# Expert hidden layer: the fp32 ReLU copy moved from the Scalar engine to the Vector engine, with a new semaphore and a looser reuse wait

A Trainium2 kernel in raw Bass, reviewed for correctness before it was run.

## The reference

~~~python
import numpy as np
import jax
import jax.numpy as jnp
def _softmax(x, axis=-1):
    return jax.nn.softmax(x, axis=axis)
def _gelu(x):
    return jax.nn.gelu(x, approximate=True)
def _silu(x):
    return jax.nn.silu(x)
def _sigmoid(x):
    return jax.nn.sigmoid(x)
def _layernorm(x, axis=-1, eps=1e-05):
    m = jnp.mean(x, axis=axis, keepdims=True)
    v = jnp.var(x, axis=axis, keepdims=True)
    return (x - m) / jnp.sqrt(v + eps)
def _scatter_add(tgt, idx, src, axis=0):
    return tgt.at[idx].add(src)
def _segment_sum(src, seg, n):
    return jax.ops.segment_sum(src, seg, n)
kernel_name = 'mk_adaln_attn_ffn_d1_seqx_r4_7b1700'
def setup_inputs(seed: int=0):
    np.random.seed(seed)
    _w = jnp.asarray
    def _rec_inputs():
        import jax
        import jax.numpy as jnp
        _rk = jax.random.key(seed)
        x = -0.0003929 + 0.9999 * jax.random.normal(jax.random.fold_in(_rk, 1), (64, 64, 256), jnp.float32)
        _lenS = 64 - jax.random.randint(jax.random.fold_in(_rk, 7), (64,), 0, max(1, 64 // 4) + 1, jnp.int32)
        _lenS2 = 64 - jax.random.randint(jax.random.fold_in(_rk, 8), (64,), 0, max(1, 64 // 4) + 1, jnp.int32)
        itok_B_0_2 = jax.random.randint(jax.random.fold_in(_rk, 11), (64,), 0, 3, jnp.int32)
        return (x, itok_B_0_2)
    x, itok_B_0_2 = _rec_inputs()
    def _L0_cond_setup():
        import jax, jax.numpy as jnp
        import numpy as np
        D_MODEL = 256
        D_FF = 1024
        N_EXPERTS = 5
        BATCH = 8
        SEQ = 512
        def _gated_ffn(x, wi0, wi1, wo):
            g = jax.nn.gelu(x @ wi0, approximate=True)
            l = x @ wi1
            return g * l @ wo
        key = jax.random.key(seed)
        ks = jax.random.split(key, 12)
        s = 0.02
        inp = {'hidden_states': jax.random.normal(ks[0], (BATCH, SEQ, D_MODEL), jnp.float32), 'type_label': jax.random.randint(ks[1], (BATCH,), 0, N_EXPERTS, jnp.int32), 'Wi0': jax.random.normal(ks[2], (N_EXPERTS, D_MODEL, D_FF), jnp.float32) * s, 'Wi1': jax.random.normal(ks[3], (N_EXPERTS, D_MODEL, D_FF), jnp.float32) * s, 'Wo': jax.random.normal(ks[4], (N_EXPERTS, D_FF, D_MODEL), jnp.float32) * s, 'sWi0': jax.random.normal(ks[5], (D_MODEL, D_FF), jnp.float32) * s, 'sWi1': jax.random.normal(ks[6], (D_MODEL, D_FF), jnp.float32) * s, 'sWo': jax.random.normal(ks[7], (D_FF, D_MODEL), jnp.float32) * s, 'g0': jax.random.normal(ks[8], (2 * D_MODEL, D_MODEL), jnp.float32) * s, 'g1': jax.random.normal(ks[9], (D_MODEL, 2), jnp.float32) * s}
        return inp
    _L0_cond_all = _L0_cond_setup()
    _L0_cond_in = {k: v for k, v in _L0_cond_all.items() if k in ('Wi0', 'Wi1', 'Wo', 'sWi0', 'sWi1', 'sWo', 'g0', 'g1')}
    del _L0_cond_all
    def _L0_attn_setup():
        import jax, jax.numpy as jnp
        import numpy as np
        import math
        HIDDEN = 256
        HEADS = 16
        HEAD_DIM = HIDDEN // HEADS
        B, S = (2, 512)
        def _xavier(key, shape):
            fan_in, fan_out = (shape[1], shape[0])
            limit = math.sqrt(6.0 / (fan_in + fan_out))
            return jax.random.uniform(key, shape, jnp.float32, -limit, limit)
        key = jax.random.key(seed)
        ks = jax.random.split(key, 5)
        x = jax.random.normal(ks[0], (B, S, HIDDEN), jnp.float32)
        Wq = _xavier(ks[1], (HIDDEN, HIDDEN))
        Wk = _xavier(ks[2], (HIDDEN, HIDDEN))
        Wv = _xavier(ks[3], (HIDDEN, HIDDEN))
        Wo = _xavier(ks[4], (HIDDEN, HIDDEN))
        bq = jnp.zeros((HIDDEN,), jnp.float32)
        bk = jnp.zeros((HIDDEN,), jnp.float32)
        bv = jnp.zeros((HIDDEN,), jnp.float32)
        bo = jnp.zeros((HIDDEN,), jnp.float32)
        return {'x': x, 'Wq': Wq, 'bq': bq, 'Wk': Wk, 'bk': bk, 'Wv': Wv, 'bv': bv, 'Wo': Wo, 'bo': bo}
    _L0_attn_all = _L0_attn_setup()
    _L0_attn_in = {k: v for k, v in _L0_attn_all.items() if k in ('Wq', 'bq', 'Wk', 'bk', 'Wv', 'bv', 'Wo', 'bo')}
    del _L0_attn_all
    def _L0_cond2_setup():
        import jax, jax.numpy as jnp
        import numpy as np
        B, S, D, F, E = (8, 256, 256, 1024, 4)
        def _dense(x, wi, wo):
            return jax.nn.relu(x @ wi) @ wo
        key = jax.random.key(seed)
        ks = jax.random.split(key, 10)
        scale = 0.02
        return {'hidden_states': jax.random.normal(ks[0], (B, S, D), jnp.float32), 'type_idx': jax.random.randint(ks[1], (B,), 0, 3, jnp.int32), 'expert_wi': jax.random.normal(ks[2], (E, D, F), jnp.float32) * scale, 'expert_wo': jax.random.normal(ks[3], (E, F, D), jnp.float32) * scale, 'share_wi': jax.random.normal(ks[4], (3, D, F), jnp.float32) * scale, 'share_wo': jax.random.normal(ks[5], (3, F, D), jnp.float32) * scale, 'gate_vecs': jnp.array([[0.22, 0.22, 0.2, 0.2], [0.2, 0.22, 0.22, 0.2], [0.2, 0.2, 0.22, 0.22]], jnp.float32), 'gate_w1': jax.random.normal(ks[6], (4 * D, D), jnp.float32) * scale, 'gate_w2': jax.random.normal(ks[7], (D, 4), jnp.float32) * scale}
    _L0_cond2_all = _L0_cond2_setup()
    _L0_cond2_in = {k: v for k, v in _L0_cond2_all.items() if k in ('expert_wi', 'expert_wo', 'share_wi', 'share_wo', 'gate_vecs', 'gate_w1', 'gate_w2')}
    del _L0_cond2_all
    def _L0_ffn_setup():
        import jax, jax.numpy as jnp
        import numpy as np
        N_EMBD = 256
        N_EXPERTS = 8
        TOP_K = 2
        CAPACITY_FACTOR = 1.25
        key = jax.random.key(seed)
        ks = jax.random.split(key, 8)
        B, T, C, E, H = (8, 512, N_EMBD, N_EXPERTS, 4 * N_EMBD)
        w = lambda k, shape: jax.random.normal(k, shape, jnp.float32) * 0.02
        return {'x': jax.random.normal(ks[0], (B, T, C), jnp.float32), 'rW1': w(ks[1], (C, H)), 'rb1': jnp.zeros((H,), jnp.float32), 'rW2': w(ks[2], (H, H)), 'rb2': jnp.zeros((H,), jnp.float32), 'rW3': w(ks[3], (H, E)), 'rb3': jnp.zeros((E,), jnp.float32), 'eW1': w(ks[4], (E, C, H)), 'eb1': jnp.zeros((E, H), jnp.float32), 'eW2': w(ks[5], (E, H, C)), 'eb2': jnp.zeros((E, C), jnp.float32)}
    _L0_ffn_all = _L0_ffn_setup()
    _L0_ffn_in = {k: v for k, v in _L0_ffn_all.items() if k in ('rW1', 'rb1', 'rW2', 'rb2', 'rW3', 'rb3', 'eW1', 'eb1', 'eW2', 'eb2')}
    del _L0_ffn_all
    return {'x': x, 'itok_B_0_2': itok_B_0_2, 'L0_cond_Wi0': _L0_cond_in['Wi0'], 'L0_cond_Wi1': _L0_cond_in['Wi1'], 'L0_cond_Wo': _L0_cond_in['Wo'], 'L0_cond_sWi0': _L0_cond_in['sWi0'], 'L0_cond_sWi1': _L0_cond_in['sWi1'], 'L0_cond_sWo': _L0_cond_in['sWo'], 'L0_cond_g0': _L0_cond_in['g0'], 'L0_cond_g1': _L0_cond_in['g1'], 'L0_attn_Wq': _L0_attn_in['Wq'], 'L0_attn_bq': _L0_attn_in['bq'], 'L0_attn_Wk': _L0_attn_in['Wk'], 'L0_attn_bk': _L0_attn_in['bk'], 'L0_attn_Wv': _L0_attn_in['Wv'], 'L0_attn_bv': _L0_attn_in['bv'], 'L0_attn_Wo': _L0_attn_in['Wo'], 'L0_attn_bo': _L0_attn_in['bo'], 'L0_cond2_expert_wi': _L0_cond2_in['expert_wi'], 'L0_cond2_expert_wo': _L0_cond2_in['expert_wo'], 'L0_cond2_share_wi': _L0_cond2_in['share_wi'], 'L0_cond2_share_wo': _L0_cond2_in['share_wo'], 'L0_cond2_gate_vecs': _L0_cond2_in['gate_vecs'], 'L0_cond2_gate_w1': _L0_cond2_in['gate_w1'], 'L0_cond2_gate_w2': _L0_cond2_in['gate_w2'], 'L0_ffn_rW1': _L0_ffn_in['rW1'], 'L0_ffn_rb1': _L0_ffn_in['rb1'], 'L0_ffn_rW2': _L0_ffn_in['rW2'], 'L0_ffn_rb2': _L0_ffn_in['rb2'], 'L0_ffn_rW3': _L0_ffn_in['rW3'], 'L0_ffn_rb3': _L0_ffn_in['rb3'], 'L0_ffn_eW1': _L0_ffn_in['eW1'], 'L0_ffn_eb1': _L0_ffn_in['eb1'], 'L0_ffn_eW2': _L0_ffn_in['eW2'], 'L0_ffn_eb2': _L0_ffn_in['eb2']}
def reference(x, itok_B_0_2, L0_cond_Wi0, L0_cond_Wi1, L0_cond_Wo, L0_cond_sWi0, L0_cond_sWi1, L0_cond_sWo, L0_cond_g0, L0_cond_g1, L0_attn_Wq, L0_attn_bq, L0_attn_Wk, L0_attn_bk, L0_attn_Wv, L0_attn_bv, L0_attn_Wo, L0_attn_bo, L0_cond2_expert_wi, L0_cond2_expert_wo, L0_cond2_share_wi, L0_cond2_share_wo, L0_cond2_gate_vecs, L0_cond2_gate_w1, L0_cond2_gate_w2, L0_ffn_rW1, L0_ffn_rb1, L0_ffn_rW2, L0_ffn_rb2, L0_ffn_rW3, L0_ffn_rb3, L0_ffn_eW1, L0_ffn_eb1, L0_ffn_eW2, L0_ffn_eb2):
    import jax
    import jax.numpy as jnp
    def _L0_cond_ref(hidden_states, type_label, Wi0, Wi1, Wo, sWi0, sWi1, sWo, g0, g1):
        import jax, jax.numpy as jnp
        import numpy as np
        D_MODEL = 256
        D_FF = 1024
        N_EXPERTS = 5
        BATCH = 8
        SEQ = 512
        def _gated_ffn(x, wi0, wi1, wo):
            g = jax.nn.gelu(x @ wi0, approximate=True)
            l = x @ wi1
            return g * l @ wo
        share_out = _gated_ffn(hidden_states, sWi0, sWi1, sWo)
        wi0 = Wi0[type_label]
        wi1 = Wi1[type_label]
        wo = Wo[type_label]
        hg = jax.nn.gelu(jnp.einsum('bsd,bdf->bsf', hidden_states, wi0), approximate=True)
        hl = jnp.einsum('bsd,bdf->bsf', hidden_states, wi1)
        expert_out = jnp.einsum('bsf,bfd->bsd', hg * hl, wo)
        gate_in = jnp.concatenate([expert_out[:, 0], share_out[:, 0]], axis=-1)
        weights = jax.nn.softmax(jax.nn.relu(gate_in @ g0) @ g1, axis=-1)
        w0 = weights[:, 0][:, None, None]
        w1 = weights[:, 1][:, None, None]
        return expert_out * w0 + share_out * w1
    def _L0_attn_ref(x, Wq, bq, Wk, bk, Wv, bv, Wo, bo):
        import jax, jax.numpy as jnp
        import numpy as np
        import math
        HIDDEN = 256
        HEADS = 16
        HEAD_DIM = HIDDEN // HEADS
        B, S = (2, 512)
        def _xavier(key, shape):
            fan_in, fan_out = (shape[1], shape[0])
            limit = math.sqrt(6.0 / (fan_in + fan_out))
            return jax.random.uniform(key, shape, jnp.float32, -limit, limit)
        b, s, d = x.shape
        h, hd = (HEADS, HEAD_DIM)
        q = (x @ Wq.T + bq).reshape(b, s, h, hd).transpose(0, 2, 1, 3)
        k = (x @ Wk.T + bk).reshape(b, s, h, hd).transpose(0, 2, 1, 3)
        v = (x @ Wv.T + bv).reshape(b, s, h, hd).transpose(0, 2, 1, 3)
        scores = jnp.einsum('bhqd,bhkd->bhqk', q, k) / math.sqrt(hd)
        causal = jnp.tril(jnp.ones((s, s), bool))
        scores = jnp.where(causal, scores, -jnp.inf)
        attn = jax.nn.softmax(scores, axis=-1)
        out = jnp.einsum('bhqk,bhkd->bhqd', attn, v)
        out = out.transpose(0, 2, 1, 3).reshape(b, s, d)
        return out @ Wo.T + bo
    def _L0_cond2_ref(hidden_states, type_idx, expert_wi, expert_wo, share_wi, share_wo, gate_vecs, gate_w1, gate_w2):
        import jax, jax.numpy as jnp
        import numpy as np
        B, S, D, F, E = (8, 256, 256, 1024, 4)
        def _dense(x, wi, wo):
            return jax.nn.relu(x @ wi) @ wo
        s0 = _dense(hidden_states, share_wi[0], share_wo[0])
        s1 = _dense(hidden_states, share_wi[1], share_wo[1])
        s2 = _dense(hidden_states, share_wi[2], share_wo[2])
        idx_a = type_idx
        idx_b = type_idx + 1
        out_a = jnp.einsum('bsf,bfd->bsd', jax.nn.relu(jnp.einsum('bsd,bdf->bsf', hidden_states, expert_wi[idx_a])), expert_wo[idx_a])
        out_b = jnp.einsum('bsf,bfd->bsd', jax.nn.relu(jnp.einsum('bsd,bdf->bsf', hidden_states, expert_wi[idx_b])), expert_wo[idx_b])
        p = jax.nn.softmax(gate_vecs / 0.1, axis=-1)
        wa = p[type_idx, idx_a][:, None, None]
        wb = p[type_idx, idx_b][:, None, None]
        expert_out = out_a * wa + out_b * wb
        gi = jnp.concatenate([expert_out[:, 0], s0[:, 0], s1[:, 0], s2[:, 0]], axis=-1)
        g = jax.nn.softmax(jax.nn.relu(gi @ gate_w1) @ gate_w2, axis=-1)
        out = expert_out * g[:, 0, None, None] + s0 * g[:, 1, None, None] + s1 * g[:, 2, None, None] + s2 * g[:, 3, None, None]
        return out
    def _L0_ffn_ref(x, rW1, rb1, rW2, rb2, rW3, rb3, eW1, eb1, eW2, eb2):
        import jax, jax.numpy as jnp
        import numpy as np
        N_EMBD = 256
        N_EXPERTS = 8
        TOP_K = 2
        CAPACITY_FACTOR = 1.25
        B, T, C = x.shape
        E = rb3.shape[0]
        k = TOP_K
        capacity = int(T / E * CAPACITY_FACTOR)
        h = jax.nn.relu(x @ rW1 + rb1)
        h = jax.nn.relu(h @ rW2 + rb2)
        scales = jax.nn.softmax(h @ rW3 + rb3, axis=-1)
        topk_scales, topk_experts = jax.lax.top_k(scales, k)
        e_flat = topk_experts.reshape(B, T * k)
        onehot = jax.nn.one_hot(e_flat, E, dtype=jnp.int32)
        pos_excl = jnp.cumsum(onehot, axis=1) - onehot
        pos = jnp.take_along_axis(pos_excl, e_flat[..., None], axis=-1)[..., 0]
        keep = pos < capacity
        pos_c = jnp.where(keep, pos, capacity)
        b_idx = jnp.broadcast_to(jnp.arange(B)[:, None], (B, T * k))
        x_rep = jnp.repeat(x, k, axis=1)
        dispatched = jnp.zeros((E, B, capacity, C), x.dtype)
        dispatched = dispatched.at[e_flat, b_idx, pos_c].set(jnp.where(keep[..., None], x_rep, 0.0), mode='drop')
        hh = jax.nn.relu(jnp.einsum('ebnc,ech->ebnh', dispatched, eW1) + eb1[:, None, None, :])
        eout = jnp.einsum('ebnh,ehc->ebnc', hh, eW2) + eb2[:, None, None, :]
        gathered = eout[e_flat, b_idx, pos_c]
        gathered = jnp.where(keep[..., None], gathered, 0.0).reshape(B, T, k, C)
        out = jnp.sum(topk_scales[..., None] * gathered, axis=2)
        return out
    x = x + _L0_attn_ref(_L0_cond_ref(x, itok_B_0_2, L0_cond_Wi0, L0_cond_Wi1, L0_cond_Wo, L0_cond_sWi0, L0_cond_sWi1, L0_cond_sWo, L0_cond_g0, L0_cond_g1), L0_attn_Wq, L0_attn_bq, L0_attn_Wk, L0_attn_bk, L0_attn_Wv, L0_attn_bv, L0_attn_Wo, L0_attn_bo)
    x = x + _L0_ffn_ref(_L0_cond2_ref(x, itok_B_0_2, L0_cond2_expert_wi, L0_cond2_expert_wo, L0_cond2_share_wi, L0_cond2_share_wo, L0_cond2_gate_vecs, L0_cond2_gate_w1, L0_cond2_gate_w2), L0_ffn_rW1, L0_ffn_rb1, L0_ffn_rW2, L0_ffn_rb2, L0_ffn_rW3, L0_ffn_rb3, L0_ffn_eW1, L0_ffn_eb1, L0_ffn_eW2, L0_ffn_eb2)
    return x
_drawn_inputs = setup_inputs
def setup_inputs(seed=0):
    import zlib
    import numpy as np
    out = dict(_drawn_inputs(seed))
    spreads = {'L0_attn_bq': (0.0, 0.1),
     'L0_attn_bk': (0.0, 0.1),
     'L0_attn_bv': (0.0, 0.1),
     'L0_attn_bo': (0.0, 0.1),
     'L0_ffn_rb1': (0.0, 0.1),
     'L0_ffn_rb2': (0.0, 0.1),
     'L0_ffn_rb3': (0.0, 0.1),
     'L0_ffn_eb1': (0.0, 0.1),
     'L0_ffn_eb2': (0.0, 0.1)}
    factors = {}
    for name, (base, spread) in spreads.items():
        noise = np.random.default_rng([zlib.crc32(name.encode()), seed]).standard_normal(out[name].shape)
        drawn = base * np.exp(spread * noise) if base else spread * noise
        out[name] = jnp.asarray(drawn.astype(out[name].dtype))
    for name, factor in factors.items():
        out[name] = (out[name] * factor).astype(out[name].dtype)
    return out
~~~

## The kernel before

This version passed the check below.

Parts that the change does not touch are left out, as marked.

~~~python
import numpy as np
import concourse.bass as bass
from concourse import mybir
from contextlib import ExitStack
F32, F16, BF16, I32, U32 = (mybir.dt.float32, mybir.dt.float16, mybir.dt.bfloat16,
                            mybir.dt.int32, mybir.dt.uint32)
ALU = mybir.AluOpType
ACT = mybir.ActivationFunctionType
AX = mybir.AxisListType
ds = bass.ds
B, S, D, F = 64, 64, 256, 1024
NT = B * S
KC, FC = D // 128, F // 128
H, HD = 16, 16
TYPES, E2 = 3, 4
NE, CAP = 8, int(S / 8 * 1.25)
GB = 4
CH = GB * S
NCH = (B + TYPES * (GB - 1)) // GB
NTP = NT + CH
MAT = 2048
SLOT = 2 * MAT
NSLOT = 15
SLOTS = NE * CAP
NA = B // GB
NP = B // 2
FIRST_MOE = 31
TILES = ((0, 1, 2), (3, 4))
PER_E = B * CAP
SX, SW = 4.0, 64.0
SH = SX * SW
SO = SH * SW
SY, SA = 16.0, 16.0
SQ = SY * SA
SZ = 8.0
SR = SZ * SW
SEO, SCW = 64.0, 16.0
MASKED = -1e30
C_SHARE = (0, 1, 2)
C_EXP = 5
E_SHARE = ((3, 4), (1, 2), (13, 14))
E_EXP = 5
ATTN_W = 0
R_W1, R_W2 = 0, (3, 4, 1, 2)
MOE_W = ((13, 14), (10, 0))
ATTN_WORK = 5
FIRST_SLOTS = (3, 4, 13)
HID_SLOT = 14
SHIFT_SLOT = 14
H1_SLOT, H2_SLOT, ZSRC_SLOT = 5, 7, 9
XE_SLOT, CT_SLOT = 5, 11
UNITS = 8 * KC * 2
EBF_SLOT = 1
def build(nc, a):
    ctx = ExitStack()
    with ctx:
        def sb(name, shape, dt):
            return ctx.enter_context(nc.sbuf_tensor(name, shape, dt))
        def sem(name):
            return ctx.enter_context(nc.semaphore(name))
        def scratch(name, shape, dt):
            return nc.dram_tensor(name, shape, dt, kind="Internal").ap()
# ... lines 63 to 87 left out
        ps = ctx.enter_context(nc.psum_tensor("ps", [128, 8, 512], F32))
# ... lines 89 to 129 left out
        bv_sum = small[:, 125:127]
        h1 = region(H1_SLOT, 16384, F16).rearrange("p (f h n) -> p f h n", f=FC, h=2)
        h2 = region(H2_SLOT, 16384, F16).rearrange("p (f h n) -> p f h n", f=FC, h=2)
        zsrcs = region(ZSRC_SLOT, 16384, F32).rearrange("p (u j k n) -> p u j k n", u=2, j=4, k=KC)
        w3 = small[:, 128:192].bitcast(F16).rearrange("p (f c) -> p f c", f=FC)
        def sel(i):
            return misc[:, 4 * NE * i:4 * NE * (i + 1)].rearrange("p (t e) -> p t e", t=4)
# ... lines 137 to 144 left out
        eo = misc[:, 0:1280].bitcast(F16).rearrange("p (u h n) -> p u h n", u=5, h=2)
        ev = misc[:, 2048:2048 + 2 * D].rearrange("p (u n) -> p u n", u=2)
        piece = misc[:, 5440:6464].bitcast(F16).rearrange("p (u h n) -> p u h n", u=2, h=2)
        turn_ps = ps[:, 7, :].bitcast(F16)
# ... lines 149 to 157 left out
        ebf = [xh[:, :, :, :].rearrange("p h k n -> p (h k n)")[:, 0:B // 2 * 2 * D].rearrange("p (b c) -> p b c", b=B // 2),
               region(EBF_SLOT, B // 2 * 2 * D * 2, F16).rearrange("p (b c) -> p b c", b=B // 2)]
        x1f = [v.rearrange("p (b k n) -> p b k n", b=16, k=KC) for v in (
            wstage[:, 0, :], wstage[:, 1, :], region(MOE_W[0][0], 8192, F32), region(MOE_W[0][1], 8192, F32))]
        yo = region(XE_SLOT, B * KC * S * 4, F32).rearrange("p (t b k n) -> p t b k n", t=NP, b=2, k=KC)
        egt = misc[:, 1280:1280 + 2 * 384].rearrange("p (u n) -> p u n", u=2)
        ab = bias[:, 0:8].rearrange("p (w k) -> p w k", w=4)
        rb1, rb2 = bias[:, 8:16], bias[:, 16:24]
        eb1 = bias[:, 24:88]
        rb3 = small[:, 96:104]
        part_sum = small[:, 0:4 * NE].rearrange("p (t e) -> p t e", t=4)
        slot_row = small[:, 112:122]
        itok_i, itok_f, rank = small[0:B, 192:193].bitcast(I32), small[0:B, 193:194], small[0:B, 194:195]
        gate_vec, type_oh, cnt = small[:, 196:208], small[0:B, 208:211], small[:, 212:215]
        starts, nchunks = small[:, 216:219], small[:, 220:223]
        gsum, tmp3 = small[:, 224:227], small[:, 228:231]
        scr = misc[:, 256:512]
        ones = misc[:, 0:128]
        batch_oh = misc[0:B, 128:192]
        gate_w1 = misc[:, 4608:6656].rearrange("p (k n) -> p k n", k=4 * KC)
        gate_w2 = misc[:, 1024:1032].rearrange("p (k j) -> p k j", k=2)
        gate_w2c = misc[:, 5632:5636].rearrange("p (k j) -> p k j", k=2)
        gate_hid = misc[:, 2048:2176].rearrange("p (k n) -> p k n", k=2)
        gate_rep = misc[:, 2560:3584].rearrange("p (j k n) -> p j k n", j=4, k=2)
        gate_mx = misc[:, 2304:2368]
        T_START, T_OFFC, T_OFFE, T_POS, T_PERM = 0, 20, 40, 64, 84
        cshare_d = scratch("cshare_d", [128, KC, NTP], F32)
        cexp_d = scratch("cexp_d", [128, KC, NTP], F32)
        parts_d = scratch("parts_d", [2 * (NE - 1), 128, 2, MAT], F16)
        x1_d = scratch("x1_d", [128, B, KC, S], F32)
        src_d = [scratch(f"src{j}_d", [128, KC, NTP], F32) for j in range(4)]
        s = {n: sem(n) for n in (
            "iotas", "dve", "small_in", "bias_in", "order_oh", "order_mm", "soft_sub", "soft_exp",
            "tables", "perm", "consts",
            "w_first_in0", "w_first_in1", "w_first_in2", "w_first_hi", "w_first_lo", "w_in0", "w_in1", "w_hi", "w_ready", "x_half", "x_in0", "x_in1", "x_hi", "x_lo",
            "gw_in", "gate_mm", "gate_rdy", "gates",
            "exsh_in0", "exsh_in1", "y_make", "y_hi", "y_lo", "qk_mm", "qk_hi", "qk_lo", "kpar", "qbd_in", "sa_mm",
            "mx", "turn_mm", "shift", "st_mm", "exp", "p_lo", "pv_mm", "norm", "rs_wide", "den_out", "o_hi", "o_lo",
            "v_mm", "v_hi", "v_lo", "wo_mm", "xin_in", "xb", "x1", "x1_hi", "x1_lo", "x1_out",
            "z_in0", "z_in1", "zchain", "z_sum", "z_hi", "z_lo", "r_mm", "r_hi", "r_lo", "l_mm", "lpart",
            "w3_in", "w3",
            "oh", "pos_mm", "slot_oh", "d01", "zt_mm", "zt", "dp_mm", "xe_hi", "xe_lo", "ct_mm", "ct",
            "mw_lo", "mw_st0", "mw_st1", "mw_in0", "mw_in1", "eb2_in", "m_mm", "m_hi", "m_lo", "m_out", "ev", "eo_hi", "eo_lo", "eo_st0", "eo_st1", "eo_st2", "eo_st3", "eo_st4",
            "eo_sp0", "eo_sp1", "eo_sp2", "eo_sp3", "eo_sp4",
            "x1_in0", "x1_in1", "x1_in2", "x1_in3", "fin_mm", "fin", "fin_st", "fin_sp")}
        class FfnPass:
            def __init__(self, name, iters, n, gated, dynamic, two_experts, slots, need_w, out_d, feat, follows=None):
                self.name, self.iters, self.n, self.gated = name, iters, n, gated
                self.dynamic, self.two_experts, self.slots, self.need_w = dynamic, two_experts, slots, need_w
                self.out_d, self.feat = out_d, feat
                self.lead = 2 if gated and n == 512 else 3
                self.i0 = 0
                if follows is None:
                    self.l1, self.hi, self.h, self.l2, self.ev, self.feat_done, self.st = (
                        sem(f"{name}_{x}") for x in ("l1", "hi", "hidden", "l2", "evac", "feat", "store"))
                else:
                    self.i0 = follows.i0 + follows.iters
                    self.l1, self.hi, self.h, self.l2, self.ev, self.feat_done, self.st = (
                        follows.l1, follows.hi, follows.h, follows.l2, follows.ev, follows.feat_done, follows.st)
                if gated:
                    self.g, self.mul = sem(f"{name}_gelu"), sem(f"{name}_mul")
                self.nl2 = self.nev = 2 * (self.i0 + iters)
                self.nst = iters if two_experts else 2 * (self.i0 + iters)
            def bank(self, st, gate):
                if self.gated and self.n == 512:
                    return 2 * (st % 2) + gate, 0
                return st % 4, gate * self.n
            def fbuf(self, st):
                u = st % (1024 // self.n)
                return hidden_f32[:, u * self.n:(u + 1) * self.n]
            def gbuf(self, st):
                return gt[:, (st % 2) * 512:(st % 2) * 512 + 512] if self.n == 512 \
                    else gt[:, (st % 4) * 256:(st % 4) * 256 + 256]
        cs = FfnPass("cs", B // 16, 512, True, False, False, C_SHARE, 0, cshare_d, 1)
        ce = FfnPass("ce", NCH // 2, CH, True, True, False, C_EXP, 9, cexp_d, 0)
        es = []
        for j in range(3):
            es.append(FfnPass(f"s{j}", B // 16, 512, False, False, False, E_SHARE[j], 11 + (0, 3, 5)[j], src_d[1 + j], 1 + j,
                              es[-1] if es else None))
        ee = FfnPass("ee", NCH, CH, False, True, True, E_EXP, 24, src_d[0], 0)
        passes = [cs, ce] + es + [ee]
        def before(p):
            return {"ce": cs, "s1": es[0], "s2": es[1], "ee": es[2]}.get(p.name)
        def w16(slot, part, col, width=128):
            lo = slot * SLOT + part * MAT + col
            return arena[:, lo:lo + width]
        SPLIT = ((0, 0), (0, 1), (1, 0))
# ... lines 245 to 268 left out
        PREP = {"cs": (0, 9, 6, 1), "ce": (9, 5, 2, 4), "s0": (14, 8, 4, 1), "s1": (22, 5, 4, 2), "s2": (27, 2, 4, 4),
# ... lines 270 to 295 left out
        def _(pool):
# ... lines 297 to 312 left out
            def y_sum(c):
# ... lines 314 to 317 left out
                pool.wait_ge(s["y_make"], y_made(c) - 1)
                nc.gpsimd.tensor_tensor(ex[:, u], ex[:, u], sh[:, u], ALU.add).then_inc(s["y_make"], 1)
            def y_low(c):
                pool.wait_ge(s["y_hi"], c + 1)
# ... lines 322 to 338 left out
            for n in range(8 * (NE - 1)):
                pool.wait_ge(s["mw_lo"], n + 1)
                pool.dma_start(parts_d[n // 4, :, :, (n % 4) * 512:(n % 4 + 1) * 512], piece[:, n % 2]
                               ).then_inc(s[f"mw_st{n % 2}"], 16)
# ... lines 343 to 346 left out
            for e in range(NE):
                for t in range(5):
                    if e == NE - 2 and t == 3:
                        pool.wait_ge(s["m_out"], 2 * (NE - 1))
                        x1_back(2)
                        x1_back(3)
                    pool.wait_ge(s["eo_lo"], e * 5 + (t + 1))
                    expert_store(pool, "eo_sp", e, t, 1)
            out_stores(pool, "fin_sp", 2)
        @block.sync
        def _(sp):
# ... lines 358 to 372 left out
            def stores(p):
# ... lines 374 to 381 left out
                if p is cs:
                    x_group(0, 0, True)
                    sp.dma_start(first_stage[2], a["c_swo"]).then_inc(s["w_first_in2"], 16)
                    x_group(0, 1, True)
                    sp.dma_start(bias[:, :], a["bias"]).then_inc(s["bias_in"], 16)
                    sp.dma_start(rb3, a["rb3"].partition_broadcast(128)).then_inc(s["bias_in"], 16)
                    x_group(1, 0)
# ... lines 389 to 456 left out
            def expert_weights(e):
                if e >= 2:
                    sp.wait_ge(s["m_out"], 2 * (e - 1))
                for w in range(2):
                    slot = MOE_W[e % 2][w]
# ... lines 462 to 469 left out
            sp.wait_ge(s["xe_lo"], UNITS // 2)
            sp.dma_start(misc[:, 4608:6656], a["eb2"].partition_broadcast(128)).then_inc(s["eb2_in"], 16)
            for e in range(NE):
                for t in range(5):
                    if t == 3 and e + 2 < NE:
                        expert_weights(e + 2)
                    sp.wait_ge(s["eo_lo"], e * 5 + (t + 1))
                    expert_store(sp, "eo_st", e, t, 0)
            out_stores(sp, "fin_st", 0)
# ... lines 479 to 481 left out
        def _(pe):
# ... lines 483 to 492 left out
            def ffn(p):
# ... lines 494 to 502 left out
                if prev is not None:
                    pe.wait_ge(prev.ev, prev.nev)
                def at_chunk(i, half):
                    if not p.dynamic:
# ... lines 507 to 534 left out
                def second(i, st, place):
                    half, f = divmod(st, FC)
                    if f == 0 and not (isinstance(i, int) and i == 0):
                        pe.wait_ge(p.ev, (i + p.i0) * 2 + (half - 1))
                    if p is cs and isinstance(i, int) and i == 0 and st == 0:
                        pe.wait_ge(s["w_first_lo"], 3)
# ... lines 541 to 579 left out
            def gate(kc_in, n_out, turn, p_last):
                pe.wait_ge(s["gw_in"], 32 * turn)
                pe.wait_ge(p_last.feat_done, p_last.nst)
                pe.wait_ge(p_last.ev, p_last.nev)
                for m in range(2):
                    for k in range(kc_in):
# ... lines 586 to 841 left out
            def expert_in(e, st):
# ... lines 843 to 849 left out
                for k in range(KC):
                    for j, (wp, xp) in enumerate(SPLIT):
                        last = mm(ps[:, (e * 16 + st) % 3, 0:n], w16(MOE_W[e % 2][0], wp, k * F + f * 128),
                                  xe[:, xp, k, e * PER_E + c0:e * PER_E + c0 + n],
                                  start=(k == 0 and j == 0), stop=(k == KC - 1 and j == 2))
                last.then_inc(s["m_mm"], 1)
            def expert_out(e, st):
                half, f = divmod(st, FC)
                if f == 0 and e > 0:
                    pe.wait_ge(s["ev"], e * 5 + (-2 if half == 0 else 0))
                pe.wait_ge(s["m_lo"], e * 16 + (st + 1))
                for i_t, t in enumerate(TILES[half]):
                    for j, (hp, wp) in enumerate(SPLIT):
# ... lines 863 to 865 left out
                if f == FC - 1:
                    last.then_inc(s["m_out"], 1)
            for g in range(3):
                expert_in(0, g)
            for g in range(NE * 16):
                expert_out(*divmod(g, 16))
                if g + 3 < NE * 16:
                    expert_in(*divmod(g + 3, 16))
            pe.wait_ge(s["ev"], 5 * NE)
            def combine(q, u):
                if q > 0:
# ... lines 877 to 893 left out
        def _(act):
# ... lines 895 to 919 left out
            def ffn(p):
                def hidden(i, st):
# ... lines 922 to 927 left out
                    else:
                        fn(hid[:, st % 4, 0, 0:p.n], ps[:, bank, col:col + p.n], ACT.Relu).then_inc(p.hi, 1)
                def evacuate(i, half):
                    act.wait_ge(p.l2, (i + p.i0) * 2 + (half + 1))
                    if half == 0 and isinstance(i, int) and i == 0 and before(p) is not None:
                        act.wait_ge(before(p).st, 16 * before(p).nst)
                    if p.two_experts:
                        if half == 0:
# ... lines 936 to 938 left out
                            fn(outb[:, :, 0:p.n], ps[:, 4:6, 0:p.n], ACT.Copy,
                               scale=wab[:, 0, ds(i, 1)]).then_inc(p.ev, 1)
                        return
                    if p is cs and i == 0 and half == 0:
# ... lines 943 to 945 left out
                    fn(outb[:, :, 0:p.n], ps[:, 4 + 2 * half:6 + 2 * half, 0:p.n], ACT.Copy,
                       scale=1 / SO).then_inc(p.ev, 1)
                def body(i, first, lastone):
                    for st in range(16):
# ... lines 950 to 982 left out
            def exponentials(c, r):
# ... lines 984 to 987 left out
                fn(pt[:, c % 2, r, 0].rearrange("p m g b n -> p (m g b n)"), src, ACT.Exp, scale=0.25 / (SQ * SQ))
                fn(prob[:, r, :], src, ACT.Exp, scale=0.25 / (SQ * SQ)).then_inc(s["exp"], 1)
            def o_high(c):
                act.wait_ge(s["norm"], 2 * c + 2)
# ... lines 992 to 1000 left out
            for i in range(-1, NA + 2):
# ... lines 1002 to 1008 left out
                if 0 <= i < NA:
                    act.wait_ge(s["turn_mm"], max(2 * i, 1))
                    fn(shift[0:64, :], ps[0:64, 7, 0:128], ACT.Copy).then_inc(s["shift"], 1)
                if 0 <= i - 2 < NA:
# ... lines 1013 to 1037 left out
            def rhidden(c, st, fresh):
                act.wait_ge(s["r_mm"], c * 16 + (st + 1))
                if st < FC:
                    src, dst, b_, scale = ps[:, st % 4, :], h1[:, st, 0, :], rb1[:, st:st + 1], 1.0
                else:
                    fo = st - FC
                    src, dst, b_, scale = ps[:, 4 + fo % 2, :], h2[:, fo, 0, :], rb2[:, fo:fo + 1], 1 / SW
                if not (fresh and st < 2):
                    act.wait_ge(s["r_lo"], c * 16 + (st - 1))
                fn(gt[:, (st % 2) * 512:(st % 2 + 1) * 512], src, ACT.Relu, bias=b_, scale=scale)
                fn(dst, src, ACT.Relu, bias=b_, scale=scale).then_inc(s["r_hi"], 1)
            def turned_z(c, pair):
                act.wait_ge(s["zt_mm"], c * 2 + (pair + 1))
# ... lines 1051 to 1062 left out
                   turn_ps[0:SLOTS, :].rearrange("p (h n) -> p h n", h=2), ACT.Copy).then_inc(s["ct"], 1)
            def piece_high(n):
                i, q = FIRST_MOE + n // 4, n % 4
                if q == 0:
                    act.wait_ge(s[f"w_in{i % 2}"], 16 * (i // 2 + 1))
                if n >= 2:
                    act.wait_ge(s[f"mw_st{n % 2}"], 16 * (n // 2))
                fn(piece[:, n % 2, 0, :], wstage[:, i % 2, q * 512:(q + 1) * 512], ACT.Copy, scale=SW).then_inc(s["w_hi"], 1)
            def router(c, fresh, more):
                for st in range(16):
                    rhidden(c, st, fresh)
                    if more and st in (8, 11):
                        z_parts(c * 2 + (2 if st == 8 else 3), 0 if st == 8 else 1)
                    if not fresh and st == 8:
                        soft(c - 1)
                    if st in (9, 12):
                        turned_z(c, int(st == 12))
                    if not fresh and st == 13:
                        one_hots(c - 1)
                    if not fresh and st == 14:
                        turned_weights(c - 1)
                    if st >= 9:
                        piece_high(c * 7 + st - 9)
            z_parts(0, 0)
            z_parts(1, 1)
            router(0, True, True)
            for c in range(1, 8):
                router(c, False, c < 7)
            def gather(unit):
                act.wait_ge(s["dp_mm"], unit + 1)
                fn(xe_group(0, unit), dp(unit), ACT.Copy).then_inc(s["xe_hi"], 1)
            soft(7)
            for unit in range(0, UNITS, 2):
                gather(unit)
                if unit == 10:
                    one_hots(7)
                if unit == 12:
                    turned_weights(7)
            def ehidden(e, st):
                half, f = divmod(st, FC)
                n = len(TILES[half]) * 128
                act.wait_ge(s["m_mm"], e * 16 + (st + 1))
                if e * 16 + st >= 2:
                    act.wait_ge(s["m_lo"], e * 16 + st - 1)
                b_ = eb1[:, e * FC + f:e * FC + f + 1]
                src = ps[:, (e * 16 + st) % 3, 0:n]
                fn(egt[:, st % 2, 0:n], src, ACT.Relu, bias=b_)
                fn(hid[:, st % 4, 0, 0:n], src, ACT.Relu, bias=b_).then_inc(s["m_hi"], 1)
            def eout(e, half, tiles=None):
                for t in (tiles or TILES[half]):
                    act.wait_ge(s["ev"], e * 5 + (t + 1))
                    if e > 0:
                        act.wait_ge(s[f"eo_st{t}"], e * 32)
                        act.wait_ge(s[f"eo_sp{t}"], e * 32)
                    fn(eo[:, t, 0, :], ev[:, t % 2, :], ACT.Copy).then_inc(s["eo_hi"], 1)
            def expert(e, fresh=False):
                if fresh:
                    act.wait_ge(s["consts"], 1)
                for st in range(16):
                    ehidden(e, st)
                    if st in (1, 2) and not fresh:
                        eout(e - 1, 1, (2 + st,))
                    if st in (8, 9, 10):
                        eout(e, 0, (st - 8,))
            expert(0, True)
            for e in range(1, NE):
                expert(e)
            eout(NE - 1, 1)
            out_stores(act, "fin_st", 1)
        @block.vector
        def _(dve):
            v = nc.vector
            links = [0]
            def link(ins):
                ins.then_inc(s["dve"], 1)
                links[0] += 1
                dve.wait_ge(s["dve"], links[0])
            dve.wait_ge(s["iotas"], 2)
            v.memset(ones, 1.0)
            link(v.tensor_scalar(upper[:, :], row[:, :], pidx[:, 0:1], None, ALU.is_gt))
            dve.wait_ge(s["small_in"], 32)
            link(v.tensor_copy(itok_f, itok_i))
            v.tensor_scalar(type_oh, row[0:B, 0:TYPES], itok_f, None, ALU.is_equal).then_inc(s["order_oh"], 1)
            gv = gate_vec.rearrange("p (t e) -> p t e", t=TYPES)
            link(v.reduce_max(gsum, gv, AX.X))
            v.tensor_tensor(gv, gv, gsum.unsqueeze(2).to_broadcast([128, TYPES, E2]), ALU.subtract).then_inc(s["soft_sub"], 1)
            dve.wait_ge(s["order_mm"], 1)
            v.memset(starts[:, 0:1], 0.0)
            link(v.tensor_copy(cnt, ps[:, 0, 0:TYPES]))
            v.tensor_copy(starts[:, 1:2], cnt[:, 0:1])
            link(v.tensor_tensor(starts[:, 2:3], cnt[:, 0:1], cnt[:, 1:2], ALU.add))
            link(v.tensor_tensor(tmp3[0:B, :], ps[0:B, 1, 0:TYPES], starts[0:B, :], ALU.add))
            link(v.tensor_tensor(tmp3[0:B, :], tmp3[0:B, :], type_oh, ALU.mult))
            link(v.reduce_sum(rank, tmp3[0:B, :], AX.X))
# ... lines 1157 to 1163 left out
            v.tensor_copy(tbl[0:1, T_PERM:T_PERM + B], ps[0:1, 2, 0:B]).then_inc(s["perm"], 1)
            link(v.tensor_tensor(nchunks[:, 1:2], nchunks[:, 0:1], nchunks[:, 1:2], ALU.add))
            p0, p1, start, typ, t_ = (scr[:, 96 + 20 * j:116 + 20 * j] for j in range(5))
            v.tensor_scalar(p0, row[:, 0:20], nchunks[:, 0:1], None, ALU.is_ge)
            link(v.tensor_scalar(p1, row[:, 0:20], nchunks[:, 1:2], None, ALU.is_ge))
            link(v.tensor_tensor(typ, p0, p1, ALU.add))
            link(v.tensor_scalar(scr[:, 200:202], nchunks[:, 0:2], -float(GB), None, ALU.mult))
            link(v.tensor_tensor(scr[:, 200:202], scr[:, 200:202], starts[:, 1:3], ALU.add))
            link(v.tensor_tensor(scr[:, 201:202], scr[:, 201:202], scr[:, 200:201], ALU.subtract))
            link(v.tensor_scalar(start, row[:, 0:20], float(GB), None, ALU.mult))
            link(v.tensor_scalar(t_, p0, scr[:, 200:201], None, ALU.mult))
            link(v.tensor_tensor(start, start, t_, ALU.add))
            link(v.tensor_scalar(t_, p1, scr[:, 201:202], None, ALU.mult))
            link(v.tensor_tensor(start, start, t_, ALU.add))
            link(v.tensor_scalar(start, start, float(B), None, ALU.min))
            v.tensor_copy(tbl[:, T_POS:T_POS + 20], start)
# ... lines 1180 to 1229 left out
            def bias_scale():
# ... lines 1231 to 1233 left out
                v.tensor_tensor(bv2[:, :, 1], ab[:, 2, :], bv2[:, :, 0], ALU.subtract)
                v.tensor_scalar(bias[:, 8:88], bias[:, 8:88], SR, None, ALU.mult).then_inc(s["consts"], 1)
            def weight_low(i, q):
                dve.wait_ge(s["w_hi"], 4 * i + q + 1)
# ... lines 1238 to 1241 left out
            def ffn(p):
                def hidden(i, st):
                    bank, col = p.bank(st, 1 if p.gated else 0)
                    src, n = ps[:, bank, col:col + p.n], (i + p.i0) * 16 + (st + 1)
                    if p.gated:
                        dve.wait_ge(p.g, n)
                        v.tensor_tensor(p.fbuf(st), src, p.gbuf(st), ALU.mult).then_inc(p.mul, 1)
                        dve.wait_ge(p.hi, n)
                        v.tensor_tensor(hid[:, st % 4, 1, 0:p.n], p.fbuf(st), hid[:, st % 4, 0, 0:p.n],
                                        ALU.subtract).then_inc(p.h, 1)
                    else:
                        dve.wait_ge(p.hi, n)
                        v.scalar_tensor_tensor(hid[:, st % 4, 1, 0:p.n], src, 0.0, hid[:, st % 4, 0, 0:p.n],
                                               ALU.max, ALU.subtract).then_inc(p.h, 1)
                def evacuate(i, half):
                    if p.two_experts:
                        if half == 0:
                            return
                        dve.wait_ge(p.l2, i * 2 + 2)
                        dve.wait_ge(p.ev, i * 2 + 1)
                        v.scalar_tensor_tensor(outb[:, :, 0:p.n], ps[:, 6:8, 0:p.n], wab[:, 1, ds(i, 1)],
                                               outb[:, :, 0:p.n], ALU.mult, ALU.add).then_inc(p.ev, 1)
                def feature(i, half):
                    if p.two_experts:
                        if half == 0:
                            return
                        dve.wait_ge(p.ev, i * 2 + 2)
                    else:
                        dve.wait_ge(p.ev, (i + p.i0) * 2 + (half + 1))
                    nb = p.n // S
                    if p.dynamic:
# ... lines 1273 to 1303 left out
            def gate(n_out, turn):
# ... lines 1305 to 1309 left out
                dve.wait_ge(s["gate_mm"], 2 * turn - 1)
                v.tensor_scalar(gate_hid, ps[:, 0:2, 0:B], 0.0, None, ALU.max).then_inc(s["gate_rdy"], 1)
                dve.wait_ge(s["gate_mm"], 2 * turn)
                logits = ps[:, 2, 0:n_out * B].rearrange("p (j b) -> p b j", j=n_out)
# ... lines 1314 to 1362 left out
            for i in range(-1, NA + 2):
# ... lines 1364 to 1389 left out
                if 0 <= i - 2 < NA:
# ... lines 1391 to 1395 left out
                    v.scalar_tensor_tensor(x1.rearrange("p k n -> p (k n)"), ps[:, 6, :], 1 / (SQ * SA),
                                           xin.rearrange("p k n -> p (k n)"), ALU.mult, ALU.add).then_inc(s["x1"], 1)
                if 0 <= i < NA:
                    probs_low(i, 0)
# ... lines 1400 to 1416 left out
            def z_make(c, u):
# ... lines 1418 to 1423 left out
                v.tensor_tensor(zsrc[:, 0:2, :, :].rearrange("p j k n -> p j (k n)"),
                                zsrc[:, 0:2, :, :].rearrange("p j k n -> p j (k n)"),
                                zsrc[:, 2:4, :, :].rearrange("p j k n -> p j (k n)"), ALU.add).then_inc(s["zchain"], 1)
                dve.wait_ge(s["zchain"], k * 2 + 2)
                v.tensor_tensor(zsrc[:, 0, :, :], zsrc[:, 0, :, :], zsrc[:, 1, :, :], ALU.add).then_inc(s["z_sum"], 1)
                dve.wait_ge(s["z_hi"], k + 1)
                cols = ds(k * CH, CH)
# ... lines 1431 to 1437 left out
            def logits(c):
                dve.wait_ge(s["l_mm"], c + 1)
                l4 = ps[:, 6, 0:8 * NE].rearrange("p (t h e) -> p t h e", t=4, h=2)
                v.scalar_tensor_tensor(part_sum, l4[:, :, 0, :], 1 / (SR * SW), rb3.unsqueeze(1).to_broadcast([128, 4, NE]),
                                       ALU.mult, ALU.add).then_inc(s["lpart"], 1)
                dve.wait_ge(s["lpart"], c + 1)
                link(v.scalar_tensor_tensor(logit, l4[:, :, 1, :], 1 / (SR * SW), part_sum, ALU.mult, ALU.add))
# ... lines 1445 to 1466 left out
            def place(c):
                dve.wait_ge(s["pos_mm"], c + 1)
                link(v.tensor_copy(flat(pos), ps[:, 6, 64:64 + 4 * NE]))
                link(v.scalar_tensor_tensor(pos, oh0, -64.0, pos, ALU.mult, ALU.add))
                if c >= 1:
                    dve.wait_ge(s["d01"], c)
# ... lines 1473 to 1484 left out
            def piece_low(n):
                i, q = FIRST_MOE + n // 4, n % 4
                dve.wait_ge(s["w_hi"], 4 * i + q + 1)
                last = v.scalar_tensor_tensor(piece[:, n % 2, 1, :], wstage[:, i % 2, q * 512:(q + 1) * 512], SW, piece[:, n % 2, 0, :],
                                              ALU.mult, ALU.subtract)
                last.then_inc(s["mw_lo"], 1)
                if q == 3:
                    dve.wait_ge(s["mw_lo"], n + 1)
                    dve.sem_inc(s["w_ready"], 1)
            def router(c):
                for st in range(16):
                    dve.wait_ge(s["r_hi"], c * 16 + (st + 1))
                    dst = h1[:, st, :, :] if st < FC else h2[:, st - FC, :, :]
                    v.tensor_tensor(dst[:, 1, :], gt[:, (st % 2) * 512:(st % 2 + 1) * 512], dst[:, 0, :],
                                    ALU.subtract).then_inc(s["r_lo"], 1)
                    if c > 0 and st == 7:
                        logits(c - 1)
                    if c > 0 and st == 9:
                        choose(c - 1)
                    if c > 0 and st == 12:
                        place(c - 1)
                    if c < 7 and st in (8, 11):
                        z_make(c + 1, 0 if st == 8 else 1)
                    if st >= 9:
                        piece_low(c * 7 + st - 9)
            z_make(0, 0)
            z_make(0, 1)
            for c in range(8):
                router(c)
            def gather(unit):
                dve.wait_ge(s["dp_mm"], unit + 1)
                v.tensor_copy(xe_group(1, unit), dp(unit)).then_inc(s["xe_lo"], 1)
            logits(7)
            for unit in range(1, UNITS, 2):
                if unit == 5:
                    choose(7)
                if unit == 9:
                    place(7)
                gather(unit)
            def bias_scaled():
                dve.wait_ge(s["eb2_in"], 16)
                link(v.tensor_scalar(misc[:, 4608:6656], misc[:, 4608:6656], SEO, None, ALU.mult))
            def eout(e, half, tiles=None):
                for t in (tiles or TILES[half]):
                    dve.wait_ge(s["m_out"], e * 2 + (half + 1))
                    if t >= 2:
                        dve.wait_ge(s["eo_lo"], e * 5 + (t - 1))
                    elif t == 0 and not (isinstance(e, int) and e == 0):
                        dve.wait_ge(s["eo_lo"], e * 5)
                    v.scalar_tensor_tensor(ev[:, t % 2, :], ps[:, 3 + t, 0:D], SEO / (SR * SW), misc[:, ds(e * D + 4608, D)],
                                           ALU.mult, ALU.add).then_inc(s["ev"], 1)
                    dve.wait_ge(s["eo_hi"], e * 5 + (t + 1))
                    v.tensor_tensor(eo[:, t, 1, :], ev[:, t % 2, :], eo[:, t, 0, :], ALU.subtract).then_inc(s["eo_lo"], 1)
            def expert(e, fresh=False):
                for st in range(16):
                    n = len(TILES[st // FC]) * 128
                    dve.wait_ge(s["m_hi"], e * 16 + (st + 1))
                    v.tensor_tensor(hid[:, st % 4, 1, 0:n], egt[:, st % 2, 0:n],
                                    hid[:, st % 4, 0, 0:n], ALU.subtract).then_inc(s["m_lo"], 1)
                    if fresh and st == 3:
                        bias_scaled()
                    if st in (1, 2) and not fresh:
                        eout(e - 1, 1, (2 + st,))
                    if st in (8, 9, 10):
                        eout(e, 0, (st - 8,))
            expert(0, fresh=True)
            for e in range(1, NE):
                expert(e)
            eout(NE - 1, 1)
            def output(t):
                dve.wait_ge(s["fin_mm"], t + 1)
                q, u = divmod(t, 8)
                v.scalar_tensor_tensor(yo[:, t].rearrange("p b k n -> p (b k n)"), ps[:, u, 0:256], 1 / (SEO * SCW),
                                       x1f[q][:, 2 * u:2 * u + 2].rearrange("p b k n -> p (b k n)"), ALU.mult, ALU.add
                                       ).then_inc(s["fin"], 1)
            for q in range(NP // 8):
                dve.wait_ge(s[f"x1_in{q}"], 16)
                for u in range(8):
                    output(q * 8 + u)
_NAMES = ("itok", "gv", "bias", "rb3", "x", "c_swi0", "c_swi1", "c_swo", "c_wi0", "c_wi1", "c_wo", "c_g0", "c_g1",
          "a_w", "e_wi", "e_wo", "e_swi", "e_swo", "e_g1", "e_g2", "r_w1", "r_w2", "r_w3", "m_w1", "m_w2", "eb2")
def kernel(**inputs):
    import concourse.bacc as bacc
    from concourse.bass_utils import run_bass_kernel_spmd
    g = {k.replace("L0_", ""): np.asarray(v) for k, v in inputs.items()}
    def rows(w):
        *lead, r, n = w.shape
        return np.ascontiguousarray(np.moveaxis(w.reshape(*lead, r // 128, 128, n), -2, -3)).reshape(*lead, 128, -1)
    def cols(b):
        return np.moveaxis(b.reshape(-1, b.shape[-1] // 128, 128), -1, 0).reshape(128, -1)
    def even_first(w):
        return w.reshape(D, H // 2, 2, HD).transpose(0, 2, 1, 3).reshape(D, D)
    arrays = {
        "itok": g["itok_B_0_2"].astype(np.int32).reshape(B, 1),
        "gv": g["cond2_gate_vecs"].reshape(-1),
        "bias": np.concatenate([cols(g[n]) for n in ("attn_bq", "attn_bk", "attn_bv", "attn_bo", "ffn_rb1", "ffn_rb2",
                                                     "ffn_eb1")], axis=1),
        "rb3": g["ffn_rb3"],
        "x": g["x"].reshape(B, S, KC, 128).transpose(0, 3, 2, 1).reshape(B, 128, KC * S),
# ... lines 1584 to 1597 left out
    for n in _NAMES:
        arr = np.ascontiguousarray(arrays[n])
        feeds[f"in_{n}"] = arr
        a[n] = nc.dram_tensor(f"in_{n}", arr.shape, mybir.dt.from_np(arr.dtype), kind="ExternalInput").ap()
    a["out"] = nc.dram_tensor("out_x", (B, 128, KC * S), F32, kind="ExternalOutput").ap()
# ... lines 1603 to 1606 left out
~~~

## The change

The expert hidden layer needs an fp32 ReLU result and its fp16 high half so that the low half can be formed as their difference. ScalarE used to compute both from PSUM, one after the other. The change lets VectorE compute the fp32 copy itself with a fused add and max, while ScalarE produces only the fp16 high half, so the two run side by side after each matmul. ScalarE no longer writes `egt`, so its wait on `m_lo` is relaxed from the two-deep `egt` ring to the four-deep `hid` ring.

~~~diff
--- before.py
+++ after.py
@@ -196,9 +196,9 @@
             "v_mm", "v_hi", "v_lo", "wo_mm", "xin_in", "xb", "x1", "x1_hi", "x1_lo", "x1_out",
             "z_in0", "z_in1", "zchain", "z_sum", "z_hi", "z_lo", "r_mm", "r_hi", "r_lo", "l_mm", "lpart",
             "w3_in", "w3",
             "oh", "pos_mm", "slot_oh", "d01", "zt_mm", "zt", "dp_mm", "xe_hi", "xe_lo", "ct_mm", "ct",
-            "mw_lo", "mw_st0", "mw_st1", "mw_in0", "mw_in1", "eb2_in", "m_mm", "m_hi", "m_lo", "m_out", "ev", "eo_hi", "eo_lo", "eo_st0", "eo_st1", "eo_st2", "eo_st3", "eo_st4",
+            "mw_lo", "mw_st0", "mw_st1", "mw_in0", "mw_in1", "eb2_in", "m_mm", "m_f", "m_hi", "m_lo", "m_out", "ev", "eo_hi", "eo_lo", "eo_st0", "eo_st1", "eo_st2", "eo_st3", "eo_st4",
             "eo_sp0", "eo_sp1", "eo_sp2", "eo_sp3", "eo_sp4",
             "x1_in0", "x1_in1", "x1_in2", "x1_in3", "fin_mm", "fin", "fin_st", "fin_sp")}
         class FfnPass:
             def __init__(self, name, iters, n, gated, dynamic, two_experts, slots, need_w, out_d, feat, follows=None):
@@ -1101,13 +1101,12 @@
             def ehidden(e, st):
                 half, f = divmod(st, FC)
                 n = len(TILES[half]) * 128
                 act.wait_ge(s["m_mm"], e * 16 + (st + 1))
-                if e * 16 + st >= 2:
-                    act.wait_ge(s["m_lo"], e * 16 + st - 1)
+                if e * 16 + st >= 4:
+                    act.wait_ge(s["m_lo"], e * 16 + st - 3)
                 b_ = eb1[:, e * FC + f:e * FC + f + 1]
                 src = ps[:, (e * 16 + st) % 3, 0:n]
-                fn(egt[:, st % 2, 0:n], src, ACT.Relu, bias=b_)
                 fn(hid[:, st % 4, 0, 0:n], src, ACT.Relu, bias=b_).then_inc(s["m_hi"], 1)
             def eout(e, half, tiles=None):
                 for t in (tiles or TILES[half]):
                     act.wait_ge(s["ev"], e * 5 + (t + 1))
@@ -1537,9 +1536,14 @@
                     v.tensor_tensor(eo[:, t, 1, :], ev[:, t % 2, :], eo[:, t, 0, :], ALU.subtract).then_inc(s["eo_lo"], 1)
             def expert(e, fresh=False):
                 for st in range(16):
                     n = len(TILES[st // FC]) * 128
-                    dve.wait_ge(s["m_hi"], e * 16 + (st + 1))
+                    g = e * 16 + st
+                    dve.wait_ge(s["m_mm"], g + 1)
+                    v.tensor_scalar(egt[:, st % 2, 0:n], ps[:, g % 3, 0:n], eb1[:, e * FC + st % FC:e * FC + st % FC + 1], 0.0,
+                                    ALU.add, ALU.max).then_inc(s["m_f"], 1)
+                    dve.wait_ge(s["m_f"], g + 1)
+                    dve.wait_ge(s["m_hi"], g + 1)
                     v.tensor_tensor(hid[:, st % 4, 1, 0:n], egt[:, st % 2, 0:n],
                                     hid[:, st % 4, 0, 0:n], ALU.subtract).then_inc(s["m_lo"], 1)
                     if fresh and st == 3:
                         bias_scaled()
~~~

## The check

The check is the build for the chip, then a run in the instruction-level simulator with its race detector on. The run must end, and the outputs must be finite and agree with the reference within bounds. The ways it can end:

A. it passes
B. a data race: two accesses to the same memory (SBUF, PSUM or DRAM) that nothing orders, a PSUM bank conflict among them
C. a semaphore race: a wait that different increments can meet, or an increment or clear that is not ordered with a wait and can change what the wait sees
D. deadlock or hang: instructions wait on each other for ever, whether the build finds the cycle, the simulator stops, or the run times out
E. NaN or inf turns up in an output or on the way
F. wrong values: finite, but they differ from the reference by more than the check allows
G. a read of memory that was never written or still holds another tile's data, or an access out of bounds
H. the build refuses the kernel: no space, an operand or instruction that the hardware rules do not allow, or a check of the builder such as low-precision accumulation
I. the chip stops the program with an error

## The review, before the run

Let g = e*16 + st.

**PSUM banks 0–2 (least trusted).** PE writes `ps[:, g % 3, 0:n]` and increments `m_mm`. There are now two readers:
- ScalarE runs `fn(hid[:, st % 4, 0, 0:n], src, ACT.Relu, bias=b_)` after `m_mm >= g+1` and `m_lo >= g-3`.
- VectorE runs `v.tensor_scalar(egt[...], ps[:, g % 3, 0:n], ...)` after `m_mm >= g+1` only.

VectorE's `dve.wait_ge(s["m_hi"], g + 1)` comes after its PSUM read, so it does not order the two reads. ScalarE's `m_lo >= g-3` concerns trip g-4. Both engines are released by the same matmul increment and read the same bank on all 128 partitions. At g=0 neither has any wait on the other's read.

No bytes change, so this is not a classical race. The Trainium skill's page "PSUM — Partial Sum Buffer" counts ScalarE-read against VectorE-read on one bank and quadrant as a collision. It reports an error and wrong data.

The visible older code keeps to one reader at a time:
- The ungated FFN reads PSUM on VectorE only after `p.hi`.
- The router reads its hidden banks twice on ScalarE.
- `two_experts` uses banks 4:6 on ScalarE and 6:8 on VectorE.
- The experts had banks 0–2 for ScalarE and 3–7 for VectorE.

The open question is whether the detector reports unordered reads of one bank.

**PE overwriting the bank.** `expert_in(g+3)` follows `expert_out(g)`, which waits `m_lo >= g+1`. That subtract follows both `m_f >= g+1` and `m_hi >= g+1`, so both reads are finished. Safe.

**`egt`, two slots.** VectorE is now both writer and reader.
- Read after write: `m_f >= g+1` covers it.
- Reuse at g against the subtract of g-2: the wait `m_f >= g` in trip g-1 follows a `tensor_scalar` issued after that subtract. Older code already relies on a later completion covering earlier VectorE work; for example, the unlinked `starts[:, 1:2]` copy is covered by the next `link`. Safe.
- First use: `m_mm >= 1` puts the write behind the dispatch work that fed PE. The visible neighbours `eo` (0:1280) and `ev` (2048:2560) do not overlap `egt` (1280:2048).

**`hid`, four slots.**
- ScalarE's high write at g must follow the subtract of g-4. `m_lo >= g-3` means subtracts 0 to g-4 are done, so the count is exact.
- PE's reads of trip g-4 precede `expert_in(g)` in PE order, so `m_mm >= g+1` covers them for both halves.

**Counts.** `m_f` gets one increment per trip, 128 in all, and is waited at g+1 by its own engine. `m_mm`, `m_hi` and `m_lo` keep one increment per trip. No second producer appears on any of them.

**Deadlock.** `m_mm` g+1 needs `m_lo` g-2, which VectorE has already issued. ScalarE's wait is looser than before. The `ev`/`eo_hi` exchange keeps its order: VectorE raises `ev` before it waits on `eo_hi`. Safe.

**Bias.** `eb1` has 64 columns, and `e*FC + st % FC` reaches 63. It is scaled by VectorE in `bias_scale`, long before, with many self-waits since. The column matches ScalarE's.

**Build rules.** One PSUM tensor input, a `[128,1]` fp32 pointer scalar and an immediate 0.0 are ordinary `tensor_scalar` operands, and the output is SBUF fp32. The visible semaphores rise from 149 to 150, below 256; a smaller usable limit cannot be excluded.

**Numerics.** Add then max in fp32 gives the same ReLU value as `Relu(src + bias)`, and the subtract still takes an fp32 value minus its fp16 rounding. Safe.

Everything but the shared bank closes. That bank is read by two engines with nothing between them on every one of the 128 trips.

A 0.36, B 0.54, C 0.01, D 0.02, E 0.01, F 0.02, G 0.01, H 0.02, I 0.01

Forecast: B

## The result

The version failed with a data race.

~~~text
PsumBankConflict: PSUM bank conflict (core 0): Activation READ(ps) and the earlier DVE READ(ps) both use PSUM bank 0, partitions 0-31, and nothing orders them: the earlier instruction is DVE instruction #2045 and engine Activation is only synchronized with DVE instructions through #2044. Two engines may not access one 2048-byte PSUM bank within the same 32-partition quadrant at the same time, reads included and whether or not their bytes overlap (here partitions 0-127 on DVE and 0-127 on Activation): the bank is one single-ported RAM per partition and the hardware does not arbitrate. On trn2 the NEFF runs to completion and NRT reports TRAINIUM_NC_ERROR_TYPE_PSUM_COLLISION (NRT_EXEC_COMPLETED_WITH_ERR, code 1004), a colliding read can return corrupted data and a colliding Activation or DVE write is mostly dropped; measured for every pairing of a PE write, an Activation read or write and a DVE read or write in one block, clean across quadrants and across banks. Order the two with a semaphore wait, or put them on different banks. (neuron-cc's scheduler fences such pairs, in a pass concourse does not run; Tile serializes the accesses to each PSUM bank.)
Prior Instruction I-32147 : DVE TensorScalarPtr wait:S[m_mm]>=1 out=[dt.float32@misc_set+1280:[[6656, 128], [1, 384]]] in=[dt.float32@ps_set:[[4096, 128], [1, 384]], dt.float32@bias_set+24:[[88, 128], [1, 1]], 0] op0=AluOpType.add reverse0=False op1=AluOpType.max reverse1=False apply_transpose=False is_tensor_scalar_addr=False is_scalar_tensor_tensor=False is_tensor_tensor_scan=False negate_second_output=False  update:S[m_f]++1
Current Instruction I-26805 : ACT Activation wait:S[m_mm]>=1 out=[dt.float16@misc_set+5120:[[13312, 128], [1, 384]]] in=[dt.float32@ps_set:[[4096, 128], [1, 384]], dt.float32@bias_set+24:[[88, 128], [1, 1]], 1, 0] func=ActivationFunctionType.Relu  update:S[m_hi]++1
~~~

## Why

**The fault.** The change gives PSUM banks 0–2 a second reader. VectorE now runs `v.tensor_scalar(egt[:, st % 2, 0:n], ps[:, g % 3, 0:n], ...)`, while ScalarE still runs `fn(hid[:, st % 4, 0, 0:n], src, ACT.Relu, bias=b_)` with `src = ps[:, (e * 16 + st) % 3, 0:n]`. For one trip these name the same bank and all 128 partitions.

**What each side waits for, with g = e*16 + st.**
- VectorE reads after `dve.wait_ge(s["m_mm"], g + 1)`. Its `dve.wait_ge(s["m_hi"], g + 1)` comes after that read, so it orders only the later subtract.
- ScalarE reads after `m_mm >= g + 1` and, from g = 4, after `m_lo >= g - 3`. That covers the subtracts of trips 0 to g-4. Through PE, from g = 3, `m_mm >= g + 1` also implies that the subtract of trip g-3 is finished on VectorE.

Neither side waits for the other's read in the same trip. One matmul increment releases both.

**The message.** The conflict is at g = 0:
- Both instructions carry `wait:S[m_mm]>=1`.
- Both read the start of `ps_set`, which is bank 0, with 384 columns, which is three tiles of 128.
- Both take their bias at `bias_set+24`, column 0 of `eb1`.
- The VectorE output at `misc_set+1280` is slot 0 of `egt`.

ScalarE is known to be synchronized through VectorE instruction #2044, and the conflicting read is #2045. By the code above the same pair is unordered on every one of the 128 trips; the run reports only the first.

**Why the version before was clean here.** ScalarE did both reads in its own program order. VectorE's subtract read only `egt` and `hid`, after `m_hi`. VectorE's own PSUM reads in the expert loop were `ps[:, 3 + t, 0:D]`, banks 3 to 7.

**Smallest repair (not run).** Move one existing line above the `tensor_scalar`:

~~~python
dve.wait_ge(s["m_mm"], g + 1)
dve.wait_ge(s["m_hi"], g + 1)
v.tensor_scalar(...).then_inc(s["m_f"], 1)
dve.wait_ge(s["m_f"], g + 1)
v.tensor_tensor(...).then_inc(s["m_lo"], 1)
~~~

`m_hi` is raised by the ScalarE read itself, so VectorE's read starts after that read has completed. This is a real ordering and does not merely quiet the detector.

The next use of the bank is safe too. PE refills it in `expert_in(g+3)`, issued after `expert_out(g)` has waited on `m_lo >= g + 1`, so after both reads.

The move adds no cycle. VectorE already needed `m_hi >= g + 1` before its subtract, and what it issued between the two waits raises `m_f`, on which no other engine waits.

The price is that the two reads of one trip no longer run side by side. ScalarE may still work on the next bank while VectorE works on this one. With `m_hi` waited before the read, the `m_mm` wait becomes redundant but harmless.

**Lines with nothing to do with it.**
- The relaxed `m_lo` wait: the old `m_lo >= g - 1` covered trip g-2 and would not have ordered a same-trip pair either.
- The `m_f` wait, which guards `egt` from write to read and must stay.
- The added semaphore name.

**Not settled.** The run stopped at this conflict. Nothing shows whether the repaired version passes the rest of the check or is faster than the version before.

## On a chip

Yes, harm is likely on a chip. The Trainium skill's page "PSUM — Partial Sum Buffer" reports ScalarE-read against VectorE-read on one bank and quadrant raising the collision error on 20 of 20 executes of a test with overlapping streams, with status 1004 and mostly wrong data in the colliding readers. That these two reads overlap in time here is inferred from the code, since one `m_mm` increment releases both; no chip run of this kernel is shown.

## The review in hindsight

The review was right in cause and letter. The deciding step was to ask what orders the two readers of the bank. It noticed that the `m_hi` wait "comes after its PSUM read, so it does not order the two reads", and that ScalarE's `m_lo >= g-3` "concerns trip g-4". It also named g=0, the trip that the message shows.

Listing how the older code kept one reader per bank at a time helped, because it showed the change breaking a pattern the visible code otherwise holds to.

The 0.36 on passing rested on one doubt: "whether the detector reports unordered reads of one bank." No line of the code could settle that, and the rule it cited already treats read against read as a collision, so the hedge was larger than the evidence for it. The claim that the first write to `egt` sits "behind the dispatch work that fed PE" rests partly on left-out lines and played no part in the result.

## What to carry to other kernels

When work on a PSUM tile is split between ScalarE and VectorE, treat two reads of one bank and quadrant as a conflict that needs ordering, even though no byte changes. Check that the wait on the other engine stands before the PSUM read and not merely before a later use of the result. A matmul semaphore that releases both engines orders each after that matmul but not against the other.
